# A change to a kernel

A Trainium2 kernel in Tile. Each change is traced through the code before it is run; then its result is given, and at the end why.

## The inputs

From the reference program:

~~~python
kernel_name = 'mk_cond_seq_d1_seqx_r2_8b4419'
_drawn_inputs = setup_inputs
def setup_inputs(seed: int=0):
    np.random.seed(seed)
    _w = jnp.asarray
    def _rec_inputs():
        import jax
        import jax.numpy as jnp
        _rk = jax.random.key(seed)
        x = -0.0003929 + 0.9999 * jax.random.normal(jax.random.fold_in(_rk, 1), (4, 1024, 512), jnp.float32)
        _lenS = 1024 - jax.random.randint(jax.random.fold_in(_rk, 7), (4,), 0, max(1, 1024 // 4) + 1, jnp.int32)
        _lenS2 = 1024 - jax.random.randint(jax.random.fold_in(_rk, 8), (4,), 0, max(1, 1024 // 4) + 1, jnp.int32)
        cond_256 = -0.0209273 + 1.04763 * jax.random.normal(jax.random.fold_in(_rk, 11), (4, 128), jnp.float32)
        return (x, cond_256)
    x, cond_256 = _rec_inputs()
    def _L0_cond_setup():
        import jax, jax.numpy as jnp
        import numpy as np
        EPS = 1e-06
        def act_quant(x):
            scale = 127.0 / jnp.clip(jnp.max(jnp.abs(x), axis=-1, keepdims=True), 1e-05, None)
            return jnp.clip(jnp.round(x * scale), -128.0, 127.0) / scale
        def weight_quant(w):
            scale = 1.0 / jnp.clip(jnp.mean(jnp.abs(w)), 1e-05, None)
            return jnp.clip(jnp.round(w * scale), -1.0, 1.0) / scale
        key = jax.random.key(seed)
        k0, k1, k2, k3, k4 = jax.random.split(key, 5)
        B, S, D, FF, C = (4, 2048, 512, 2048, 128)
        return {'x': jax.random.normal(k0, (B, S, D), jnp.float32), 'cond': jax.random.normal(k1, (B, C), jnp.float32), 'norm_w': jax.random.normal(k2, (D, C), jnp.float32) * 0.02, 'up_w': jax.random.normal(k3, (2 * FF, D), jnp.float32) * 0.02, 'down_w': jax.random.normal(k4, (D, FF), jnp.float32) * 0.02}
    _L0_cond_all = _L0_cond_setup()
    _L0_cond_in = {k: v for k, v in _L0_cond_all.items() if k in ('norm_w', 'up_w', 'down_w')}
    del _L0_cond_all
    return {'x': x, 'cond_256': cond_256, 'L0_cond_norm_w': _L0_cond_in['norm_w'], 'L0_cond_up_w': _L0_cond_in['up_w'], 'L0_cond_down_w': _L0_cond_in['down_w']}
def setup_inputs(seed=0):
    import zlib
    import numpy as np
    out = dict(_drawn_inputs(seed))
    spreads = {}
    factors = {}
    for name, (base, spread) in spreads.items():
        noise = np.random.default_rng([zlib.crc32(name.encode()), seed]).standard_normal(out[name].shape)
        drawn = base * np.exp(spread * noise) if base else spread * noise
        out[name] = jnp.asarray(drawn.astype(out[name].dtype))
    for name, factor in factors.items():
        out[name] = (out[name] * factor).astype(out[name].dtype)
    return out
~~~

## The kernel

This version passes the check below. Parts that the changes do not touch are left out, as marked.

~~~python
from contextlib import ExitStack
import concourse.bass as bass
import concourse.tile as tile
from concourse import bass_isa, mybir
from concourse.masks import make_identity
from concourse._compat import with_exitstack
F32 = mybir.dt.float32
F16 = mybir.dt.float16
BF16 = mybir.dt.bfloat16
I32 = mybir.dt.int32
AF = mybir.ActivationFunctionType
ALU = mybir.AluOpType
AX = mybir.AxisListType
PSUM = bass.MemoryType.PSUM
P = 128
EXPONENT = 0x7F800000
MAGIC = 1.5 * 2.0**23
EPS = 1e-6
W_UP = 2.0**12
X_UP = 2.0**8
C_ALL = 7
SX = {0: 0, 1: 1, 4: 2, 5: 3, 6: 4}
SY = {3: 0, 2: 1}
@with_exitstack
def glu_quant_kernel(
    ctx: ExitStack,
    tc: tile.TileContext,
    x: bass.AP,
    cond: bass.AP,
    norm_w: bass.AP,
    up_w: bass.AP,
    down_w: bass.AP,
    out: bass.AP,
):
    nc = tc.nc
    PE, ACT, DVE, POOL, SP = nc.tensor, nc.scalar, nc.vector, nc.gpsimd, nc.sync
    B, S, D = x.shape
    C = cond.shape[1]
    FF = down_w.shape[1]
    TOK = 512
    HALF = D // 2
    NA = TOK // P
    NK = D // P
    NJ = FF // P
    xf = x.flatten_outer_dims()
    of = out.flatten_outer_dims()
    xv = xf.rearrange("(b h a r) d -> b a r h d", b=B, h=2, a=NA)
    G = P // B
    cpool = ctx.enter_context(tc.tile_pool(name="const", bufs=1))
    sm = ctx.enter_context(tc.tile_pool(name="small", bufs=2))
    wpool = ctx.enter_context(tc.tile_pool(name="work", bufs=2))
    psum = ctx.enter_context(tc.tile_pool(name="psum", bufs=2, space=PSUM))
    ident = cpool.tile([P, P], F32, name="ident")
    make_identity(nc, ident)
    neghalf = cpool.tile([P, 4], F32, name="neghalf")
    DVE.memset(neghalf, -0.5)
    one = cpool.tile([P, 1], F32, name="one")
    DVE.memset(one, 1.0)
    ones = one.to_broadcast([P, P])
    R = cpool.tile([P, 2, NA * 2048], F32, name="R")
    M_AT = NA * C_ALL * HALF
    NSLOT = NJ + 2
    H = cpool.tile([P, NSLOT, 2, TOK], F32, name="H")
    wd = cpool.tile([P, NJ, D], BF16, name="wd")
    SXY = cpool.tile([P, 2, 7, 2, HALF], F16, name="SXY")
    s_dram = tc.dram_tile([NJ, P, 7 * 2 * HALF], F16, name="s_dram")
    rows_dram = tc.dram_tile([P, D], F32, name="rows_dram")
    def t_view(b):
        v = R[:, b % 2].bitcast(F16)[:, : NA * C_ALL * 2 * HALF]
        return v.rearrange("p (a c l k t) -> p a c l k t", a=NA, c=C_ALL, l=2, k=2)
    def q_view(b):
        v = R[:, b % 2].bitcast(BF16)
        return v.rearrange("p (h j t) -> p h j t", h=2, j=NJ)
    def m_view(b, h):
        return R[:, b % 2, M_AT + TOK * h : M_AT + TOK * (h + 1)]
    XP = R[:, 0, 0:4096].bitcast(F16)
    XP = XP.rearrange("p (l k t) -> p l k t", l=2, k=NK)
    S_more = R[:, 0, 4096 : 4096 + 7 * HALF].bitcast(F16).rearrange(
        "p (c w f) -> p c w f", c=7, w=2
    )
    A21 = R[:, 0, 6144 : 6144 + 768].bitcast(F16).rearrange("p (n w f) -> p n w f", n=3, w=2)
    def s_tile(g):
        if g >= NJ:
            return SXY[:, (g + 1) % 2]
        return S_more if g % 3 == 2 else SXY[:, g % 3]
    def h_slots(g, n=1):
        s = g % NSLOT
        return H[:, s : s + n]
    def pow2_floor(t):
        ti = t.bitcast(I32)
        DVE.tensor_scalar(ti, ti, EXPONENT, None, ALU.bitwise_and)
    def bank(tag, bufs, shape=None, name=None):
        return psum.tile(shape or [P, TOK], F32, name=name or tag, tag=tag, bufs=bufs)
    def po_bank(name, shape=None):
        return bank("po", 3, shape, name)
    condT = cpool.tile([P, B], F32, name="condT")
    scT = cpool.tile([P, NK, B], F32, name="scT")
    dx = cpool.tile([P, B], F32, name="dx")
    ux = cpool.tile([P, B], F32, name="ux")
    nw = R[:, 1, 0:512].rearrange("p (k c) -> p k c", k=NK)
    nwT = R[:, 1, 512:1024]
    cg = R[:, 1, 1024:1152].rearrange("p (b o) -> p b o", b=B)
    junk = R[:, 1, 2048:4096].rearrange("p (n d) -> p n d", d=D)
    cn = sm.tile([B, C], F32, name="cn", bufs=1)
    def cond_load():
        SP.dma_start(out=nw, in_=norm_w.rearrange("(k p) c -> p k c", p=P))
        ACT.dma_start(out=cn, in_=cond)
    def cond_prep():
        pc = bank("E", 2, [P, B], "pc")
        PE.transpose(pc, cn, ident[:B, :B])
        DVE.tensor_copy(condT, pc)
        pt = bank("E", 2, [P, D], "pt")
        for k in range(NK):
            PE.transpose(pt[:, k * P : (k + 1) * P], nw[:, k, :], ident)
        DVE.tensor_copy(nwT, pt)
        pq = bank("A", 2, [P, NK, B], "pq")
        for k in range(NK):
            PE.matmul(pq[:, k, :], nwT[:, k * P : (k + 1) * P], condT, start=True, stop=True)
        DVE.tensor_scalar(scT, pq, 1.0, None, ALU.add)
    def cond_range():
        mx = sm.tile([P, B], F32, name="mx", bufs=1)
        DVE.tensor_reduce(
            mx, scT.rearrange("p k b -> p b k"), AX.X, ALU.max, apply_absolute_value=True
        )
        pm = bank("A", 2, [B, P], "pm")
        PE.transpose(pm, mx, ident)
        d4 = sm.tile([B, 1], F32, name="d4", bufs=1)
        DVE.tensor_reduce(d4, pm, AX.X, ALU.max)
        DVE.tensor_scalar(d4, d4, 1e-30, None, ALU.max)
        pow2_floor(d4)
        dg = sm.tile([B, B], F32, name="dg", bufs=1)
        DVE.tensor_scalar(dg, ident[:B, :B], d4, 1.0 / X_UP, ALU.mult, ALU.mult)
        pd = bank("A", 2, [P, B], "pd")
        PE.matmul(pd, ones[:B, :], dg, start=True, stop=True)
        DVE.tensor_copy(dx, pd)
        DVE.reciprocal(ux, dx)
        DVE.tensor_scalar(scT[:, :, 0], scT[:, :, 0], ux[:, 0:1], None, ALU.mult)
    def cond_rows():
        DVE.tensor_copy(cg, condT.rearrange("p (b o) -> p b o", o=1).to_broadcast([P, B, G]))
        pq = po_bank("pq_rows")
        PE.matmul(pq, cg.rearrange("p b o -> p (b o)"), nwT, start=True, stop=True)
        rows = junk[:, 0]
        DVE.tensor_scalar(rows, pq, 1.0, None, ALU.add)
        SP.dma_start(out=rows_dram, in_=rows)
    def cond_load_scale(b):
        sc = wpool.tile([P, D], F32, name=f"sc_{b}", tag="sc", bufs=1)
        for n in range(P // G):
            SP.dma_start(out=sc[n * G : (n + 1) * G, :], in_=rows_dram[b * G : (b + 1) * G, :])
        return sc
    def cond_bring(b, sc):
        DVE.tensor_scalar(sc, sc, ux[:, b : b + 1], None, ALU.mult)
    sw = cpool.tile([P, NJ, 2], F32, name="sw")
    sg0 = sm.tile([P, NJ, 2], F32, name="sg_0", tag="sg")
    up_v = up_w.rearrange("(t j p) d -> j p t d", t=2, p=P)
    W_SLOT = {1: 12, 2: 13, 0: 14}
    iv = {}
    pw = {}
    def wn(j):
        return H[:, W_SLOT[j % 3]]
    def wf(j):
        return H[:, 15 + j % 2].rearrange("p t (n f) -> p (t n) f", n=2)
    sf = H[:, 17].rearrange("p t (n f) -> p (t n) f", n=2)
    def w_load(j):
        for t in (1, 0):
            SP.dma_start(out=wn(j)[:, t], in_=up_v[j][:, t])
    def w_range(j):
        am = sm.tile([P, 2], F32, name=f"wam_{j}", tag="wam")
        DVE.tensor_reduce(am, wn(j), AX.X, ALU.max, apply_absolute_value=True)
        DVE.tensor_scalar(am, am, 1e-30, None, ALU.max)
        pow2_floor(am)
        DVE.tensor_scalar(sw[:, j, :], am, 1.0 / W_UP, None, ALU.mult)
        iv[j] = sm.tile([P, 2], F32, name=f"iv_{j}", tag="iv", bufs=3)
        DVE.reciprocal(iv[j], sw[:, j, :])
        DVE.tensor_scalar(sg0[:, j, :], sw[:, j, :], dx[:, 0:1], None, ALU.mult)
    def w_scale(j):
        for t in (1, 0):
            w = wn(j)[:, t]
            POOL.tensor_scalar(w, w, iv[j][:, t : t + 1], 1.0, ALU.mult, ALU.mult)
    def w_turn(j, banks=None):
        pw[j] = banks or [po_bank(f"pw_{j}_{t}") for t in (1, 0)]
        for n, t in enumerate((1, 0)):
            for k in range(NK):
                PE.transpose(
                    pw[j][n][:, k * P : (k + 1) * P], wn(j)[:, t, k * P : (k + 1) * P], ident
                )
    def a_parts(j):
        s = s_tile(j)
        return s[:, 0:2], A21[:, j % 3], s[:, 5]
    def w_high(j):
        gate, a21, a22 = a_parts(j)
        g, v = (p.rearrange("p (n f) -> p n f", n=2) for p in pw[j])
        ACT.copy(gate[:, :, 0], g)
        ACT.copy(a21[:, 0], v[:, 0])
        ACT.copy(a22[:, 0], v[:, 1])
    def w_low(j):
        gate, a21, a22 = a_parts(j)
        g, v = (p.rearrange("p (n f) -> p n f", n=2) for p in pw[j])
        DVE.tensor_tensor(gate[:, :, 1], g, gate[:, :, 0], ALU.subtract)
        DVE.tensor_tensor(a21[:, 1], v[:, 0], a21[:, 0], ALU.subtract)
        DVE.tensor_tensor(a22[:, 1], v[:, 1], a22[:, 0], ALU.subtract)
    def w_evac(j):
        for n in range(2):
            ACT.copy(wf(j)[:, 2 * n : 2 * n + 2].rearrange("p n f -> p (n f)"), pw[j][n])
    def s_sums(j):
        a11, a12, a21, a22 = (wf(j)[:, n] for n in range(4))
        POOL.tensor_tensor(sf[:, 0], a21, a22, ALU.add)
        POOL.tensor_tensor(sf[:, 2], a11, a21, ALU.subtract)
        POOL.tensor_tensor(sf[:, 1], sf[:, 0], a11, ALU.subtract)
        POOL.tensor_tensor(sf[:, 3], a12, sf[:, 1], ALU.subtract)
    def s_parts(j):
        s = s_tile(j)
        return (s[:, 2:5], sf[:, 0:3]), (s[:, 6:7], sf[:, 3:4])
    def s_high(j):
        for s, f in s_parts(j):
            ACT.copy(s[:, :, 0], f)
    def s_low(j, eng):
        for s, f in s_parts(j):
            eng.tensor_tensor(s[:, :, 1], f, s[:, :, 0], ALU.subtract)
    def s_spill(j):
        SP.dma_start(out=s_dram[j], in_=s_tile(j).rearrange("p c w f -> p (c w f)"))
    CUT = 5 * 2 * HALF
    def s_load_x(g):
        s = s_tile(g)[:, 0:5].rearrange("p c w f -> p (c w f)")
        SP.dma_start(out=s, in_=s_dram[g % NJ, :, :CUT])
    def s_load_y(g):
        s = s_tile(g)[:, 5:7].rearrange("p c w f -> p (c w f)")
        SP.dma_start(out=s, in_=s_dram[g % NJ, :, CUT:])
    wmean = cpool.tile([P, 1], F32, name="wmean")
    wsc = cpool.tile([P, 1], F32, name="wsc")
    wsum = cpool.tile([P, 2 * NK], F32, name="wsum")
    HF = FF // 2
    ND = 2 * NK
    def d_part(n):
        return R[:, 1, n * HF : (n + 1) * HF]
    def d_load(n):
        c, u = n // 2, n % 2
        SP.dma_start(out=d_part(n), in_=down_w[c * P : (c + 1) * P, u * HF : (u + 1) * HF])
    def d_sum(n):
        jk = wpool.tile([P, HF], BF16, name=f"djk_{n}", tag="gm", bufs=1)
        ACT.activation(jk, d_part(n), AF.Abs, accum_out=wsum[:, n : n + 1])
    def d_total():
        part = sm.tile([P, 1], F32, name="wpart", bufs=1)
        DVE.tensor_reduce(part, wsum, AX.X, ALU.add)
        pm = po_bank("pmean", [P, 1])
        PE.matmul(pm, ones, part, start=True, stop=True)
        DVE.tensor_scalar(wmean, pm, 1.0 / (D * FF), 1e-5, ALU.mult, ALU.max)
        DVE.reciprocal(wsc, wmean)
    def d_round(n):
        dn = d_part(n)
        DVE.tensor_scalar(dn, dn, wsc, 1.0, ALU.mult, ALU.min)
        DVE.tensor_scalar(dn, dn, -1.0, MAGIC, ALU.max, ALU.add)
    def d_put(n):
        c, u = n // 2, n % 2
        tn = wpool.tile([P, HF], BF16, name=f"tn_{n}", tag="gm", bufs=1)
        ACT.activation(tn, d_part(n), AF.Copy, bias=-MAGIC)
        SP.dma_start_transpose(wd[:, u * NJ // 2 : (u + 1) * NJ // 2, c * P : (c + 1) * P], tn)
    def rsqrt(ssq, rs):
        DVE.tensor_scalar(ssq, ssq, 1.0 / D, EPS, ALU.mult, ALU.add)
        POOL.tensor_tensor(rs, ssq, neghalf[:, : rs.shape[-1]], ALU.pow)
    class Tokens:
        def __init__(self, b, a, at=None, nx_at=None):
            self.b, self.a = b, a
            if at is None:
                self.xn = wpool.tile([P, 2, D], F32, name=f"xn_{b}_{a}", tag="xn", bufs=1)
                self.xt = wpool.tile([P, 4, HALF], F32, name=f"xt_{b}_{a}", tag="xt", bufs=1)
            else:
                v = h_slots(at, 2)
                self.xn = v[:, 0]
                self.xt = v[:, 1].rearrange("p h (n d) -> p (h n) d", n=2)
            self.nx_at = nx_at
        def load(self):
            SP.dma_start(out=self.xn, in_=xv[self.b, self.a])
        def norm(self):
            b, a = self.b, self.a
            jk = self.xt.rearrange("p (h n) d -> p h (n d)", h=2)
            ssq = sm.tile([P, 2], F32, name=f"ssq_{b}_{a}", tag="ssq")
            self.rs = sm.tile([P, 2], F32, name=f"rs_{b}_{a}", tag="rs")
            for h in range(2):
                ACT.activation(
                    jk[:, h], self.xn[:, h], AF.Square, accum_out=ssq[:, h : h + 1]
                )
            rsqrt(ssq, self.rs)
        def scale(self, sc):
            xn, xt = self.xn, self.xt
            for h in range(2):
                if self.b == 1:
                    r = self.rs[:, h : h + 1]
                    DVE.scalar_tensor_tensor(xn[:, h], xn[:, h], r, sc, ALU.mult, ALU.mult)
                    continue
                ACT.activation(xn[:, h], xn[:, h], AF.Copy, scale=self.rs[:, h : h + 1])
                POOL.tensor_tensor(xn[:, h], xn[:, h], sc, ALU.mult)
            if self.b > 1:
                self.sums()
        def sums(self):
            xn, xt = self.xn, self.xt
            b11, b21 = xn[:, 0, :HALF], xn[:, 0, HALF:]
            b12, b22 = xn[:, 1, :HALF], xn[:, 1, HALF:]
            POOL.tensor_tensor(xt[:, 3], b22, b12, ALU.subtract)
            POOL.tensor_tensor(xt[:, 1], b12, b11, ALU.subtract)
            POOL.tensor_tensor(xt[:, 2], xt[:, 3], b11, ALU.add)
            POOL.tensor_tensor(xt[:, 0], b21, xt[:, 2], ALU.subtract)
        def parts(self):
            nx = self.nx
            return [
                (nx[:, 0:2], self.xn[:, 0].rearrange("p (c d) -> p c d", c=2)),
                (nx[:, 2:3], self.xn[:, 1:2, HALF:]),
                (nx[:, 3:7], self.xt),
            ]
        def high(self):
            if self.nx_at is None:
                self.nx = wpool.tile(
                    [P, C_ALL, 2, HALF], F16, name=f"nx_{self.b}_{self.a}", tag="nx", bufs=1
                )
            else:
                v = h_slots(self.nx_at, 2).bitcast(F16).rearrange("p s h t -> p (s h t)")
                self.nx = v[:, : C_ALL * 2 * HALF].rearrange(
                    "p (c l d) -> p c l d", c=C_ALL, l=2
                )
            for n, f in self.parts():
                ACT.copy(n[:, :, 0], f)
        def low(self, eng):
            for n, f in self.parts():
                eng.tensor_tensor(n[:, :, 1], f, n[:, :, 0], ALU.subtract)
        def turn(self):
            SP.dma_start_transpose(
                t_view(self.b)[:, self.a].rearrange("p c l k t -> p (c l k) t"),
                self.nx.rearrange("p c l d -> p (c l d)"),
            )
    TERMS = [(w, 1 - w, k) for w in (1, 0) for k in range(2)] + [(0, 0, k) for k in range(2)]
    def product(c, g, ps, start, stop):
        s = s_tile(g)[:, SX[c] if c in SX else 5 + SY[c]]
        s = s.rearrange("p w (k f) -> p w k f", k=2)
        tv = t_view(g // NJ)
        o = ps.rearrange("p (a t) -> p a t", t=P)
        for n, (w, l, k) in enumerate(TERMS):
            PE.matmul(
                o, s[:, w, k, :], tv[:, :, c, l, k, :],
                start=start and n == 0, stop=stop and n == len(TERMS) - 1,
                skip_group_check=True,
            )
    def plain(j, t, h, ps):
        gate, a21, a22 = a_parts(j)
        a = [gate[:, 0], gate[:, 1]] if t else [a21, a22]
        a = [v.rearrange("p w (k f) -> p w k f", k=2) for v in a]
        terms = [(w, 1 - w, k) for k in range(NK) for w in (1, 0)]
        high = [(0, 0, k) for k in range(NK)]
        terms = high + terms if j == 0 else terms + high
        for n, (w, l, k) in enumerate(terms):
            PE.matmul(
                ps, a[k // 2][:, w, k % 2, :], XP[:, l, k, h * TOK : (h + 1) * TOK],
                start=n == 0, stop=n == len(terms) - 1,
            )
    sg = {0: sg0}
    def gains(b):
        sg[b] = sm.tile([P, NJ, 2], F32, name=f"sg_{b}", tag="sg")
        DVE.tensor_scalar(sg[b], sw, dx[:, b : b + 1], None, ALU.mult)
    def gain(g, t):
        return sg[g // NJ][:, g % NJ, t : t + 1]
    def h_half(g, h):
        return h_slots(g)[:, 0, h]
    def nothing():
        pass
    def plain_half(j, h, between=nothing):
        pg = bank("A", 2, name=f"pg_{j}_{h}") if h else bank("B", 1, name=f"pg_{j}_{h}")
        plain(j, 1, h, pg)
        t1 = wpool.tile([P, TOK], F32, name=f"g_{j}_{h}", tag="t1")
        ACT.activation(t1, pg, AF.Gelu, scale=gain(j, 1))
        between()
        pv = bank("E", 2, name=f"pv_{j}_{h}")
        plain(j, 0, h, pv)
        DVE.scalar_tensor_tensor(h_half(j, h), pv, gain(j, 0), t1, ALU.mult, ALU.mult)
    live = {}
    def slot(g, x=nothing, y=nothing, z=nothing, middle=nothing, late=nothing):
        up = g < B * NJ
        prev = live.pop(g - 1, None)
        if up:
            cur = live[g] = {}
            cur["A"] = bank("A", 2, name=f"A_{g}")
            product(0, g, cur["A"], True, True)
            pb = bank("B", 1, name=f"B_{g}")
            ACT.copy(pb, cur["A"])
            cur["E"] = bank("E", 2, name=f"E_{g}")
            product(4, g, cur["E"], True, True)
            cur["v"] = wpool.tile([P, TOK], F32, name=f"v_{g}", tag="v")
            ACT.copy(cur["v"], cur["E"])
            product(1, g, pb, False, True)
            cur["t1"] = wpool.tile([P, TOK], F32, name=f"t1_{g}", tag="t1")
            ACT.activation(cur["t1"], pb, AF.Gelu, scale=gain(g, 1))
        if prev:
            product(3, g - 1, prev["A"], False, True)
            DVE.scalar_tensor_tensor(
                h_half(g - 1, 0), prev["A"], gain(g - 1, 0), prev["t1"], ALU.mult, ALU.mult
            )
        x()
        if up:
            product(5, g, cur["A"], False, True)
            cur["t2"] = wpool.tile([P, TOK], F32, name=f"t2_{g}", tag="t2")
# ... lines 398 to 413 left out
    def pair_max(b, i, h):
        v = h_slots(b * NJ + 2 * i, 2)[:, :, h].rearrange("p j t -> p t j")
        m = m_view(b, h)
        if i == 0:
            return [lambda: DVE.tensor_reduce(m, v, AX.X, ALU.max, apply_absolute_value=True)]
        gm = []
        def largest():
            gm.append(wpool.tile([P, TOK], F32, name=f"gm_{b}_{i}_{h}", tag="gm", bufs=1))
            DVE.tensor_reduce(gm[0], v, AX.X, ALU.max, apply_absolute_value=True)
        return [largest, lambda: DVE.tensor_tensor(m, m, gm[0], ALU.max)]
    ready = sm.tile([P, 1], F32, name="ready", bufs=1)
    DVE.memset(ready, 0.0)
    def get_ready():
        POOL.partition_all_reduce(ready, ready, P, bass_isa.ReduceOp.max)
    def am_tile(b):
        return wpool.tile([P, 2 * TOK], F32, name=f"am_{b}", tag="am", bufs=1)
    def token_max(b, h, am):
        c = slice(h * TOK, (h + 1) * TOK)
        POOL.partition_all_reduce(am[:, c], m_view(b, h), P, bass_isa.ReduceOp.max)
    def token_scale(h, am):
        c = slice(h * TOK, (h + 1) * TOK)
        yield 0.5, lambda: DVE.tensor_scalar(
            am[:, c], am[:, c], 1e-5, 1.0 / 127.0, ALU.max, ALU.mult
        )
        def part(n):
            c = slice(n * P, (n + 1) * P)
            return lambda: DVE.reciprocal(am[:, c], am[:, c])
        for n in range(h * NA, (h + 1) * NA):
            yield 0.9, part(n)
    def token_undo(am, dq, h, pd=None):
        n = slice(h * NA, (h + 1) * NA)
        if pd is None:
            pd = po_bank(f"pdq_{h}", [P, NA])
        for a in range(NA):
            c = (h * NA + a) * P
            PE.matmul(
                pd[:, a : a + 1], am[0:1, c : c + P], one[0:1, :], start=True, stop=True
            )
        DVE.reciprocal(dq[:, n], pd)
        DVE.tensor_scalar(dq[:, n], dq[:, n], wmean, None, ALU.mult)
    def grid_of(b, i, h):
        return h_slots(b * NJ + 2 * i, 2)[:, :, h], q_view(b)[:, h, 2 * i : 2 * i + 2]
    def quant_scale(b, i, h, s):
        v, _ = grid_of(b, i, h)
        r = s[:, h * TOK : (h + 1) * TOK].rearrange("p (o t) -> p o t", o=1)
        DVE.tensor_tensor(v, v, r.to_broadcast([P, 2, TOK]), ALU.mult)
    def quant_round(b, i, h):
        v, q = grid_of(b, i, h)
        DVE.tensor_scalar(q, v, MAGIC, MAGIC, ALU.add, ALU.subtract)
    def quant_up(b, i, h):
        v, _ = grid_of(b, i, h)
        ACT.activation(v, v, AF.Copy, bias=MAGIC)
    def quant_down(b, i, h):
        v, q = grid_of(b, i, h)
        ACT.activation(q, v, AF.Copy, bias=-MAGIC)
    def rows_of(b, h, a):
        r = b * S + h * TOK + a * P
        return slice(r, r + P)
    def down_load(b, h, a):
        xr = wpool.tile([P, D], F32, name=f"xr_{b}_{h}_{a}", tag="xr")
        SP.dma_start(out=xr, in_=xf[rows_of(b, h, a), :])
        return xr
    def down_mm(b, h, a, po, js):
        q = q_view(b)
        for j in js:
            PE.matmul(
                po, q[:, h, j, a * P : (a + 1) * P], wd[:, j, :],
                start=j == 0, stop=j == NJ - 1,
            )
    def down_end(b, h, a, po, xr, dq):
        n = h * NA + a
        DVE.scalar_tensor_tensor(xr, po, dq[:, n : n + 1], xr, ALU.mult, ALU.add)
        SP.dma_start(out=of[rows_of(b, h, a), :], in_=xr)
    start_t = sm.tile([P, 1], F32, name="start_t", bufs=1)
    ACT.activation(start_t, neghalf[:, 0:1], AF.Gelu)
    X0 = H[:, 4:8].rearrange("p s h d -> p (s h) d")
    def first_load(h):
        for i in range(2):
            n = 4 * h + 2 * i
            SP.dma_start(
                out=X0[:, n : n + 2],
                in_=xf[n * P : (n + 2) * P, :].rearrange("(s p) d -> p s d", p=P),
            )
    ssq0 = sm.tile([P, 8], F32, name="ssq0", bufs=1)
    rs0 = sm.tile([P, 8], F32, name="rs0", bufs=1)
    def first_sums(n):
        ACT.activation(junk[:, n % 4], X0[:, n], AF.Square, accum_out=ssq0[:, n : n + 1])
        DVE.scalar_tensor_tensor(
            junk[:, (n + 1) % 4], X0[:, n + 1], 1.0, X0[:, n + 1], ALU.mult, ALU.mult,
            accum_out=ssq0[:, n + 1 : n + 2],
        )
    def first_norm(n):
        rsqrt(ssq0[:, n : n + 2], rs0[:, n : n + 2])
    def first_scale(n):
        ACT.activation(X0[:, n], X0[:, n], AF.Copy, scale=rs0[:, n : n + 1])
        POOL.tensor_scalar(
            X0[:, n + 1], X0[:, n + 1], rs0[:, n + 1 : n + 2], 1.0, ALU.mult, ALU.mult
        )
    def first_turn(h, pts):
        for k in range(NK):
            for n in range(NA):
                PE.transpose(
                    pts[k][:, n * P : (n + 1) * P], X0[:, 4 * h + n, k * P : (k + 1) * P], ident
                )
    def first_split(h, k, pt):
        c = slice(h * TOK, (h + 1) * TOK)
        hi = XP[:, 0, k, c]
        ACT.activation(hi, pt, AF.Copy, scale=scT[:, k, 0:1])
        DVE.scalar_tensor_tensor(XP[:, 1, k, c], pt, scT[:, k, 0:1], hi, ALU.mult, ALU.subtract)
    first_load(0)
    cond_load()
    w_load(0)
    first_load(1)
    w_load(1)
    w_load(2)
    cond_prep()
    for n in (0, 2):
        first_sums(n)
        first_norm(n)
    cond_range()
    for n in (0, 2):
        first_scale(n)
    pts = [po_bank(f"ptx_0_{k}") for k in range(3)] + [bank("B", 1, name="ptx_0_3")]
    first_turn(0, pts)
    w_range(0)
    w_scale(0)
    w_turn(0, [bank("E", 2, name=f"pw_0_{t}") for t in (1, 0)])
    for k in range(NK):
        first_split(0, k, pts[k])
        if k == 1:
            w_high(0)
    w_low(0)
    for n in (4, 6):
        first_sums(n)
        first_norm(n)
    for n in (4, 6):
        first_scale(n)
    w_range(1)
    w_scale(1)
    def first_slots():
        pts = [po_bank(f"ptx_1_{k}") for k in range(3)] + [bank("B", 1, name="ptx_1_3")]
        first_turn(1, pts)
        w_evac(0)
        for k in range(NK):
            first_split(1, k, pts[k])
        w_turn(1)
        w_high(1)
        w_low(1)
        w_evac(1)
        w_range(2)
        w_scale(2)
        cond_rows()
    D_LOAD = {0: (4, 5), 1: (6, 7), 2: (0, 1), 3: (2, 3)}
    D_SUM = {1: (4, 5), 2: (6, 7), 3: (0, 1), 4: (2, 3)}
    D_ROUND = {5 + n: n for n in range(ND)}
    PAIRS = {3: [(0, 0), (0, 1)], 4: [(1, 0), (1, 1)], 14: [(6, 0), (6, 1)]}
    for n in range(8):
        PAIRS[6 + n] = [(2 + n // 2, n % 2)]
    TOKENS = {6: 0, 8: 1, 10: 2, 12: 3}
    toks = {}
    def first_batch(j, sc):
        if j == 0:
            w_load(3)
        elif j + 4 < NJ:
            w_load(j + 4)
        for n in D_LOAD.get(j, ()):
            d_load(n)
        if j in TOKENS:
            t = toks[j] = toks[j + 1] = Tokens(1, TOKENS[j])
            t.load()
        if j - 2 in TOKENS:
            toks[j - 2].turn()
        t = toks.get(j)
        odd = t is not None and j not in TOKENS
        if j and j + 1 < NJ:
            s_sums(j + 1)
        if odd:
            t.sums()
        if j and j + 3 < NJ:
            w_range(j + 3)
            w_scale(j + 3)
        plain_half(j, 0)
        if j == 0:
            first_slots()
            w_load(4)
        for i, h in PAIRS.get(j, ()):
            for f in pair_max(0, i, h):
                f()
        if j and j + 1 < NJ:
            s_high(j + 1)
            s_low(j + 1, POOL)
            s_spill(j + 1)
        if j + 2 < NJ:
            w_turn(j + 2)
            w_high(j + 2)
            w_low(j + 2)
            if j:
                w_evac(j + 2)
        plain_half(j, 1)
        if t and not odd:
            t.norm()
        if j == 0:
            w_range(3)
            w_scale(3)
            for n in range(2):
                s_sums(n)
                s_high(n)
                s_low(n, POOL)
                s_spill(n)
            w_evac(2)
        if t and not odd:
            t.scale(sc)
        for n in D_SUM.get(j, ()):
            d_sum(n)
        if j == 4:
            d_total()
        if j - 1 in D_ROUND:
            d_put(D_ROUND[j - 1])
        if odd:
            t.high()
            t.low(DVE)
        if j in D_ROUND:
            d_round(D_ROUND[j])
        if j in (NJ - 3, NJ - 1):
            s_load_x(NJ + (j - NJ + 3) // 2)
            s_load_y(NJ + (j - NJ + 3) // 2)
    first_batch(0, None)
    ctx.enter_context(tc.manual_schedule())
    for j in range(1, NJ):
        if j == 4:
            sc = cond_load_scale(1)
            cond_bring(1, sc)
        first_batch(j, sc if j >= 4 else None)
    PIECES = [
        (0, 0), (0, 1), (1, 0), (1, 1), (2, 0), (3, 0), (4, 0), (5, 0), (6, 0), (2, 1), (7, 0),
        (3, 1), (4, 1), (5, 1), (6, 1), (7, 1),
    ]
    BY_VECTOR = {(0, 0), (0, 1), (1, 0), (4, 0), (6, 0), (7, 0), (7, 1)}
    DOWN = {7: 1, 8: 1, 9: 1, 10: 1, 11: 2, 12: 2}
    SLOT_US = 9.07
    TILE_US = 3.45
    OWN_US = 3.0
    class Filler:
        def __init__(self):
            self.items = []
        def add(self, slot, cost, f, due=None):
            self.items.append((slot, cost, f, due))
        def run(self, now, budget):
            n = 0
            while n < len(self.items):
                slot, cost, f, due = self.items[n]
                assert due is None or now <= due, (now, due)
                if slot > now or (cost > budget and due != now):
                    n += 1
                    if slot <= now:
# ... lines 669 to 672 left out
                f(now)
            return budget
    AFTER = {"x": "y", "y": "z"}
    def after(now, n=1):
        j, p = now
        for _ in range(n):
            j, p = (j, AFTER[p]) if p in AFTER else (j + 1, "x")
        return j, p
    def add_pair(dve, act, b, i, h, at, then=None):
        steps = pair_max(b, i, h)
        for n, f in enumerate(steps):
            def go(now, f=f, last=n == len(steps) - 1):
                f()
                if last and then:
                    then(now)
            dve.add(at, 1.25 if n == 0 else 0.72, go)
    def add_pieces(dve, act, b, s, pieces, at):
        for i, h in pieces:
            slot = min(2 * i + 2, 6 if h == 0 else 8)
            def go(now, i=i, h=h, slot=slot):
                quant_scale(b, i, h, s)
                if (i, h) in BY_VECTOR:
                    quant_round(b, i, h)
                else:
                    act.add(after(now), 1.05, lambda now: quant_up(b, i, h), (slot, "y"))
                    act.add(after(now), 1.05, lambda now: quant_down(b, i, h), (slot, "y"))
            cost = 1.29 + (0.8 if (i, h) in BY_VECTOR else 0)
            dve.add(at, cost, go, (slot, "z" if (i, h) in BY_VECTOR else "x"))
    state = {}
    for b in range(1, B):
        dve, act = Filler(), Filler()
        gains(b)
        am = am_tile(b - 1)
        dq = state[b - 1] = sm.tile([P, 2 * NA], F32, name=f"dq_{b}", tag="dq")
# ... lines 707 to 732 left out
                def make(a=a, at=at, nx_at=nx_at, b=b):
                    toks[a] = Tokens(b + 1, a, at, nx_at)
                    toks[a].load()
# ... lines 736 to 757 left out
            def run(p):
                nonlocal left
                for f, _ in steps.get((j, p), ()):
                    f()
                if p == "x":
                    cap = min(left, 3.9 - mine["x"][0] - (0 if downs else mine["y"][0]))
                    left -= cap - dve.run((j, p), cap)
                elif p == "z":
                    left = dve.run((j, p), left)
                if p != "z":
                    act.run((j, p), act_left[p] - mine[p][1])
            def middle():
                for h, a in downs:
                    pos.append(po_bank(f"po_{b}_{h}_{a}"))
                    down_mm(b - 1, h, a, pos[-1], range(NJ))
            def late():
                for (h, a), xr, po in zip(downs, xrs, pos):
                    down_end(b - 1, h, a, po, xr, dq)
# ... lines 776 to 789 left out
    am = am_tile(b)
    dq = sm.tile([P, 2 * NA], F32, name="dq_end", tag="dq")
    last = NJ // 2 - 1
    old = [(n // NA, n % NA) for n in range(2 * NA)]
    XO = SXY.rearrange("p s c w f -> p (s c w f)").bitcast(F32)
    OLD_AT = {2: 1792, 3: 2304, 4: 2816, 5: 0, 6: 512}
    old_x = {}
    def old_load(n):
        if n in OLD_AT:
            xr = XO[:, OLD_AT[n] : OLD_AT[n] + D]
            SP.dma_start(out=xr, in_=xf[rows_of(b - 1, *old[n]), :])
        else:
            xr = down_load(b - 1, *old[n])
        old_x[n] = xr
    def old_tile(n):
        h, a = old[n]
        name = f"po_{b}_{h}_{a}"
        po = bank({3: "E", 5: "A", 7: "E"}[n], 2, name=name) if n in (3, 5, 7) else po_bank(name)
        down_mm(b - 1, h, a, po, range(NJ))
        return lambda: down_end(b - 1, h, a, po, old_x[n], state[b - 1])
# ... lines 810 to 812 left out
    def half_max(h):
        for f in pair_max(b, last, h):
            f()
        token_max(b, h, am)
    def first_half():
        half_max(0)
        ends.append(old_tile(1))
    slot(B * NJ, x=first_half, z=lambda: half_max(1))
    def half_steps(h):
        for _, f in token_scale(h, am):
            yield f
        for i in range(NJ // 2):
            yield lambda i=i: quant_scale(b, i, h, am)
            if i % 3 == 2:
                yield lambda i=i: quant_round(b, i, h)
            else:
                def rounds(i=i):
                    quant_up(b, i, h)
                    quant_down(b, i, h)
                yield rounds
    XR = R[:, (b - 1) % 2, 0 : 2 * NA * D].rearrange("p (n d) -> p n d", d=D)
    def last_loads():
        for n in range(2 * NA):
            SP.dma_start(out=XR[:, n], in_=xf[rows_of(b, n // NA, n % NA), :])
# ... lines 837 to 873 left out
_INS = ["x", "cond_256", "L0_cond_norm_w", "L0_cond_up_w", "L0_cond_down_w"]
_OUTS = [((4, 1024, 512), "float32")]
def kernel(**inputs):
# ... lines 877 to 883 left out
    for name in _INS:
        a = _np.ascontiguousarray(inputs[name])
        arrays[f"in_{name}_dram"] = a
        args.append(nc.dram_tensor(f"in_{name}_dram", a.shape, _mybir.dt.from_np(a.dtype), kind="ExternalInput").ap())
    for i, (shape, dtype) in enumerate(_OUTS):
        dt = _mybir.dt.from_np(_np.dtype(dtype))
        args.append(nc.dram_tensor(f"out_{i}_dram", shape, dt, kind="ExternalOutput").ap())
# ... lines 891 to 896 left out
~~~

## The check

Each version is built for the chip and then run in the instruction-level simulator with its race detector on. The run must end, and the outputs must be finite and agree with the reference within bounds. A version can fail by a data race, a semaphore race, a deadlock, NaN or inf, wrong values, a read of memory that it has not written, or a refusal by the build. The simulator fills memory that was never written with NaN and refuses most reads of bytes that still belong to an earlier tile. Tile gives a tile its slot at its first write; tiles of one tag take their slots in the order in which the code first writes them, while other ready work may be reordered; a deadlock over slots is found when the kernel is built. The race detector takes semaphore waits and drains, with what follows from them, as order. Queue order serves between TensorE's matmuls and transposes, except in the row-tile case below; on another engine it does not order a compute instruction's write after an earlier compute instruction's read, whatever the distance. It also counts as data races, when nothing orders them, two engines on one PSUM bank and 32-partition quadrant, reads included; two matmuls from different row tiles of one tiling mode into one bank and quadrant; and two Pool instructions in which different Q7 cores both read or both write the same 16 partitions, the cores being counted from each operand's start partition. A wait on an engine's compute instruction covers its earlier compute instructions. Most reads of SBUF or PSUM bytes last written under another tensor's name are refused, padding included.

## Change 1, to the kernel above

~~~diff
--- before.py
+++ after.py
@@ -51,7 +51,6 @@
     wpool = ctx.enter_context(tc.tile_pool(name="work", bufs=2))
     psum = ctx.enter_context(tc.tile_pool(name="psum", bufs=2, space=PSUM))
     ident = cpool.tile([P, P], F32, name="ident")
-    make_identity(nc, ident)
     neghalf = cpool.tile([P, 4], F32, name="neghalf")
     DVE.memset(neghalf, -0.5)
     one = cpool.tile([P, 1], F32, name="one")
@@ -64,6 +63,14 @@
     wd = cpool.tile([P, NJ, D], BF16, name="wd")
     SXY = cpool.tile([P, 2, 7, 2, HALF], F16, name="SXY")
     s_dram = tc.dram_tile([NJ, P, 7 * 2 * HALF], F16, name="s_dram")
+    eye_dram = tc.dram_tile([P * (P + 1)], F32, name="eye_dram")
+    eye = H[:, 8, 0, : P + 1]
+    DVE.memset(eye, 0.0)
+    DVE.memset(eye[:, 0:1], 1.0)
+    warm = H[:, 9, 0].bitcast(F16)[:, :TOK]
+    DVE.memset(warm, 0.0)
+    ACT.dma_start(out=eye_dram.rearrange("(p c) -> p c", p=P), in_=eye)
+    ACT.dma_start(out=ident, in_=eye_dram[: P * P].rearrange("(p c) -> p c", p=P))
     rows_dram = tc.dram_tile([P, D], F32, name="rows_dram")
     def t_view(b):
         v = R[:, b % 2].bitcast(F16)[:, : NA * C_ALL * 2 * HALF]
@@ -104,7 +111,7 @@
     cn = sm.tile([B, C], F32, name="cn", bufs=1)
     def cond_load():
         SP.dma_start(out=nw, in_=norm_w.rearrange("(k p) c -> p k c", p=P))
-        ACT.dma_start(out=cn, in_=cond)
+        SP.dma_start(out=cn, in_=cond)
     def cond_prep():
         pc = bank("E", 2, [P, B], "pc")
         PE.transpose(pc, cn, ident[:B, :B])
@@ -112,18 +119,21 @@
         pt = bank("E", 2, [P, D], "pt")
         for k in range(NK):
             PE.transpose(pt[:, k * P : (k + 1) * P], nw[:, k, :], ident)
-        DVE.tensor_copy(nwT, pt)
+        ACT.copy(nwT, pt)
+    def cond_scale():
         pq = bank("A", 2, [P, NK, B], "pq")
         for k in range(NK):
             PE.matmul(pq[:, k, :], nwT[:, k * P : (k + 1) * P], condT, start=True, stop=True)
         DVE.tensor_scalar(scT, pq, 1.0, None, ALU.add)
-    def cond_range():
+    def cond_largest():
         mx = sm.tile([P, B], F32, name="mx", bufs=1)
         DVE.tensor_reduce(
             mx, scT.rearrange("p k b -> p b k"), AX.X, ALU.max, apply_absolute_value=True
         )
         pm = bank("A", 2, [B, P], "pm")
         PE.transpose(pm, mx, ident)
+        return pm
+    def cond_range(pm):
         d4 = sm.tile([B, 1], F32, name="d4", bufs=1)
         DVE.tensor_reduce(d4, pm, AX.X, ALU.max)
         DVE.tensor_scalar(d4, d4, 1e-30, None, ALU.max)
@@ -163,22 +173,27 @@
     def w_load(j):
         for t in (1, 0):
             SP.dma_start(out=wn(j)[:, t], in_=up_v[j][:, t])
-    def w_range(j):
-        am = sm.tile([P, 2], F32, name=f"wam_{j}", tag="wam")
-        DVE.tensor_reduce(am, wn(j), AX.X, ALU.max, apply_absolute_value=True)
+    def w_range(j, t0=0, t1=2):
+        t = slice(t0, t1)
+        am = sm.tile([P, 2], F32, name=f"wam_{j}_{t0}", tag="wam")[:, t]
+        DVE.tensor_reduce(am, wn(j)[:, t], AX.X, ALU.max, apply_absolute_value=True)
         DVE.tensor_scalar(am, am, 1e-30, None, ALU.max)
         pow2_floor(am)
-        DVE.tensor_scalar(sw[:, j, :], am, 1.0 / W_UP, None, ALU.mult)
-        iv[j] = sm.tile([P, 2], F32, name=f"iv_{j}", tag="iv", bufs=3)
-        DVE.reciprocal(iv[j], sw[:, j, :])
+        DVE.tensor_scalar(sw[:, j, t], am, 1.0 / W_UP, None, ALU.mult)
+        if j not in iv:
+            iv[j] = sm.tile([P, 2], F32, name=f"iv_{j}", tag="iv", bufs=3)
+        DVE.reciprocal(iv[j][:, t], sw[:, j, t])
+    def w_gain(j):
         DVE.tensor_scalar(sg0[:, j, :], sw[:, j, :], dx[:, 0:1], None, ALU.mult)
-    def w_scale(j):
-        for t in (1, 0):
+    def w_scale(j, ts=(1, 0), eng=POOL):
+        for t in ts:
             w = wn(j)[:, t]
-            POOL.tensor_scalar(w, w, iv[j][:, t : t + 1], 1.0, ALU.mult, ALU.mult)
-    def w_turn(j, banks=None):
-        pw[j] = banks or [po_bank(f"pw_{j}_{t}") for t in (1, 0)]
-        for n, t in enumerate((1, 0)):
+            eng.tensor_scalar(w, w, iv[j][:, t : t + 1], 1.0, ALU.mult, ALU.mult)
+    def w_turn(j, banks=None, ts=(1, 0)):
+        if j not in pw:
+            pw[j] = banks or [po_bank(f"pw_{j}_{t}") for t in (1, 0)]
+        for t in ts:
+            n = 1 - t
             for k in range(NK):
                 PE.transpose(
                     pw[j][n][:, k * P : (k + 1) * P], wn(j)[:, t, k * P : (k + 1) * P], ident
@@ -186,18 +201,22 @@
     def a_parts(j):
         s = s_tile(j)
         return s[:, 0:2], A21[:, j % 3], s[:, 5]
-    def w_high(j):
+    def w_high(j, ts=(1, 0)):
         gate, a21, a22 = a_parts(j)
         g, v = (p.rearrange("p (n f) -> p n f", n=2) for p in pw[j])
-        ACT.copy(gate[:, :, 0], g)
-        ACT.copy(a21[:, 0], v[:, 0])
-        ACT.copy(a22[:, 0], v[:, 1])
-    def w_low(j):
+        if 1 in ts:
+            ACT.copy(gate[:, :, 0], g)
+        if 0 in ts:
+            ACT.copy(a21[:, 0], v[:, 0])
+            ACT.copy(a22[:, 0], v[:, 1])
+    def w_low(j, ts=(1, 0)):
         gate, a21, a22 = a_parts(j)
         g, v = (p.rearrange("p (n f) -> p n f", n=2) for p in pw[j])
-        DVE.tensor_tensor(gate[:, :, 1], g, gate[:, :, 0], ALU.subtract)
-        DVE.tensor_tensor(a21[:, 1], v[:, 0], a21[:, 0], ALU.subtract)
-        DVE.tensor_tensor(a22[:, 1], v[:, 1], a22[:, 0], ALU.subtract)
+        if 1 in ts:
+            DVE.tensor_tensor(gate[:, :, 1], g, gate[:, :, 0], ALU.subtract)
+        if 0 in ts:
+            DVE.tensor_tensor(a21[:, 1], v[:, 0], a21[:, 0], ALU.subtract)
+            DVE.tensor_tensor(a22[:, 1], v[:, 1], a22[:, 0], ALU.subtract)
     def w_evac(j):
         for n in range(2):
             ACT.copy(wf(j)[:, 2 * n : 2 * n + 2].rearrange("p n f -> p (n f)"), pw[j][n])
@@ -344,7 +363,7 @@
         a = [v.rearrange("p w (k f) -> p w k f", k=2) for v in a]
         terms = [(w, 1 - w, k) for k in range(NK) for w in (1, 0)]
         high = [(0, 0, k) for k in range(NK)]
-        terms = high + terms if j == 0 else terms + high
+        terms = high + terms if j < 2 else terms + high
         for n, (w, l, k) in enumerate(terms):
             PE.matmul(
                 ps, a[k // 2][:, w, k % 2, :], XP[:, l, k, h * TOK : (h + 1) * TOK],
@@ -484,16 +503,15 @@
         n = h * NA + a
         DVE.scalar_tensor_tensor(xr, po, dq[:, n : n + 1], xr, ALU.mult, ALU.add)
         SP.dma_start(out=of[rows_of(b, h, a), :], in_=xr)
+    ctx.enter_context(tc.manual_schedule())
     start_t = sm.tile([P, 1], F32, name="start_t", bufs=1)
     ACT.activation(start_t, neghalf[:, 0:1], AF.Gelu)
     X0 = H[:, 4:8].rearrange("p s h d -> p (s h) d")
-    def first_load(h):
-        for i in range(2):
-            n = 4 * h + 2 * i
-            SP.dma_start(
-                out=X0[:, n : n + 2],
-                in_=xf[n * P : (n + 2) * P, :].rearrange("(s p) d -> p s d", p=P),
-            )
+    def first_load(n):
+        SP.dma_start(
+            out=X0[:, n : n + 2],
+            in_=xf[n * P : (n + 2) * P, :].rearrange("(s p) d -> p s d", p=P),
+        )
     ssq0 = sm.tile([P, 8], F32, name="ssq0", bufs=1)
     rs0 = sm.tile([P, 8], F32, name="rs0", bufs=1)
     def first_sums(n):
@@ -502,67 +520,105 @@
             junk[:, (n + 1) % 4], X0[:, n + 1], 1.0, X0[:, n + 1], ALU.mult, ALU.mult,
             accum_out=ssq0[:, n + 1 : n + 2],
         )
-    def first_norm(n):
-        rsqrt(ssq0[:, n : n + 2], rs0[:, n : n + 2])
-    def first_scale(n):
-        ACT.activation(X0[:, n], X0[:, n], AF.Copy, scale=rs0[:, n : n + 1])
-        POOL.tensor_scalar(
-            X0[:, n + 1], X0[:, n + 1], rs0[:, n + 1 : n + 2], 1.0, ALU.mult, ALU.mult
+    def rsqrt_newton(t, y):
+        z = sm.tile([P, NA], F32, name="newton", bufs=1)
+        DVE.tensor_scalar(t, t, 1.0 / D, EPS, ALU.mult, ALU.add)
+        DVE.tensor_scalar(
+            y.bitcast(I32), t.bitcast(I32), 0x7FFFFFFF, 1, ALU.bitwise_xor, ALU.logical_shift_right
         )
-    def first_turn(h, pts):
+        DVE.tensor_scalar(y, y, 1.31 * 2.0**62, None, ALU.mult)
+        for _ in range(3):
+            DVE.tensor_tensor(z, y, y, ALU.mult)
+            DVE.scalar_tensor_tensor(z, z, -0.5, t, ALU.mult, ALU.mult)
+            DVE.scalar_tensor_tensor(y, z, 1.5, y, ALU.add, ALU.mult)
+    def first_scale(n, eng):
+        r = rs0[:, n : n + 1]
+        if eng is ACT:
+            ACT.activation(X0[:, n], X0[:, n], AF.Copy, scale=r)
+        else:
+            eng.tensor_scalar(X0[:, n], X0[:, n], r, 1.0, ALU.mult, ALU.mult)
+    def first_turn(n, pts):
         for k in range(NK):
-            for n in range(NA):
-                PE.transpose(
-                    pts[k][:, n * P : (n + 1) * P], X0[:, 4 * h + n, k * P : (k + 1) * P], ident
-                )
-    def first_split(h, k, pt):
+            c = (n % NA) * P
+            PE.transpose(pts[k][:, c : c + P], X0[:, n, k * P : (k + 1) * P], ident)
+    def first_high(h, k, pt):
         c = slice(h * TOK, (h + 1) * TOK)
-        hi = XP[:, 0, k, c]
-        ACT.activation(hi, pt, AF.Copy, scale=scT[:, k, 0:1])
-        DVE.scalar_tensor_tensor(XP[:, 1, k, c], pt, scT[:, k, 0:1], hi, ALU.mult, ALU.subtract)
+        ACT.activation(XP[:, 0, k, c], pt, AF.Copy, scale=scT[:, k, 0:1])
+    def first_low(h, k, pt):
+        c = slice(h * TOK, (h + 1) * TOK)
+        DVE.scalar_tensor_tensor(
+            XP[:, 1, k, c], pt, scT[:, k, 0:1], XP[:, 0, k, c], ALU.mult, ALU.subtract
+        )
+    def keep_warm(n):
+        pz = bank("A", 2, name="pz")
+        for i in range(n):
+            PE.matmul(pz, warm[:, :P], warm, start=True, stop=True)
     first_load(0)
     cond_load()
+    first_load(2)
     w_load(0)
-    first_load(1)
+    first_load(4)
     w_load(1)
+    first_load(6)
     w_load(2)
-    cond_prep()
+    keep_warm(10)
     for n in (0, 2):
         first_sums(n)
-        first_norm(n)
-    cond_range()
-    for n in (0, 2):
-        first_scale(n)
-    pts = [po_bank(f"ptx_0_{k}") for k in range(3)] + [bank("B", 1, name="ptx_0_3")]
-    first_turn(0, pts)
-    w_range(0)
-    w_scale(0)
-    w_turn(0, [bank("E", 2, name=f"pw_0_{t}") for t in (1, 0)])
-    for k in range(NK):
-        first_split(0, k, pts[k])
-        if k == 1:
-            w_high(0)
-    w_low(0)
+    cond_prep()
+    keep_warm(2)
+    rsqrt_newton(ssq0[:, 0:4], rs0[:, 0:4])
+    cond_scale()
+    keep_warm(2)
+    pm = cond_largest()
+    ptx = [po_bank(f"ptx_0_{k}") for k in range(3)] + [bank("B", 1, name="ptx_0_3")]
+    w_range(0, 1, 2)
+    for n in range(NA):
+        first_scale(n, ACT)
+    cond_range(pm)
+    for n in range(NA):
+        first_turn(n, ptx)
+    w_scale(0, (1,), DVE)
+    w_turn(0, [bank("E", 2, name=f"pw_0_{t}") for t in (1, 0)], (1,))
+    first_high(0, 0, ptx[0])
+    w_high(0, (1,))
+    w_low(0, (1,))
+    first_low(0, 0, ptx[0])
+    w_range(0, 0, 1)
+    w_scale(0, (0,))
+    w_gain(0)
+    for k in range(1, NK):
+        first_high(0, k, ptx[k])
+        first_low(0, k, ptx[k])
+    w_turn(0, ts=(0,))
+    w_high(0, (0,))
+    w_low(0, (0,))
+    w_range(1)
+    w_gain(1)
+    w_scale(1)
     for n in (4, 6):
         first_sums(n)
-        first_norm(n)
-    for n in (4, 6):
-        first_scale(n)
-    w_range(1)
-    w_scale(1)
-    def first_slots():
-        pts = [po_bank(f"ptx_1_{k}") for k in range(3)] + [bank("B", 1, name="ptx_1_3")]
-        first_turn(1, pts)
-        w_evac(0)
-        for k in range(NK):
-            first_split(1, k, pts[k])
-        w_turn(1)
-        w_high(1)
-        w_low(1)
-        w_evac(1)
-        w_range(2)
-        w_scale(2)
-        cond_rows()
+    w_evac(0)
+    plain_half(0, 0)
+    rsqrt(ssq0[:, 4:8], rs0[:, 4:8])
+    for n in range(4, 8):
+        first_scale(n, ACT if n % 2 else POOL)
+    w_turn(1)
+    w_high(1)
+    w_low(1)
+    w_evac(1)
+    w_load(3)
+    plain_half(1, 0)
+    ptx = [po_bank(f"ptx_1_{k}") for k in range(3)] + [bank("B", 1, name="ptx_1_3")]
+    for n in range(NA, 2 * NA):
+        first_turn(n, ptx)
+    for k in range(NK):
+        first_high(1, k, ptx[k])
+        first_low(1, k, ptx[k])
+    w_load(4)
+    w_range(2)
+    w_gain(2)
+    w_scale(2)
+    plain_half(0, 1)
     D_LOAD = {0: (4, 5), 1: (6, 7), 2: (0, 1), 3: (2, 3)}
     D_SUM = {1: (4, 5), 2: (6, 7), 3: (0, 1), 4: (2, 3)}
     D_ROUND = {5 + n: n for n in range(ND)}
@@ -572,9 +628,7 @@
     TOKENS = {6: 0, 8: 1, 10: 2, 12: 3}
     toks = {}
     def first_batch(j, sc):
-        if j == 0:
-            w_load(3)
-        elif j + 4 < NJ:
+        if j + 4 < NJ:
             w_load(j + 4)
         for n in D_LOAD.get(j, ()):
             d_load(n)
@@ -585,21 +639,19 @@
             toks[j - 2].turn()
         t = toks.get(j)
         odd = t is not None and j not in TOKENS
-        if j and j + 1 < NJ:
+        if j + 1 < NJ:
             s_sums(j + 1)
         if odd:
             t.sums()
-        if j and j + 3 < NJ:
+        if j + 3 < NJ:
             w_range(j + 3)
+            w_gain(j + 3)
             w_scale(j + 3)
         plain_half(j, 0)
-        if j == 0:
-            first_slots()
-            w_load(4)
         for i, h in PAIRS.get(j, ()):
             for f in pair_max(0, i, h):
                 f()
-        if j and j + 1 < NJ:
+        if j + 1 < NJ:
             s_high(j + 1)
             s_low(j + 1, POOL)
             s_spill(j + 1)
@@ -607,26 +659,16 @@
             w_turn(j + 2)
             w_high(j + 2)
             w_low(j + 2)
-            if j:
-                w_evac(j + 2)
+            w_evac(j + 2)
         plain_half(j, 1)
+        if j == 5:
+            d_total()
         if t and not odd:
             t.norm()
-        if j == 0:
-            w_range(3)
-            w_scale(3)
-            for n in range(2):
-                s_sums(n)
-                s_high(n)
-                s_low(n, POOL)
-                s_spill(n)
-            w_evac(2)
         if t and not odd:
             t.scale(sc)
         for n in D_SUM.get(j, ()):
             d_sum(n)
-        if j == 4:
-            d_total()
         if j - 1 in D_ROUND:
             d_put(D_ROUND[j - 1])
         if odd:
@@ -637,9 +679,40 @@
         if j in (NJ - 3, NJ - 1):
             s_load_x(NJ + (j - NJ + 3) // 2)
             s_load_y(NJ + (j - NJ + 3) // 2)
-    first_batch(0, None)
-    ctx.enter_context(tc.manual_schedule())
-    for j in range(1, NJ):
+    for n in D_LOAD[0] + D_LOAD[1]:
+        d_load(n)
+    s_sums(0)
+    s_high(0)
+    s_low(0, POOL)
+    s_spill(0)
+    cond_rows()
+    w_turn(2)
+    w_high(2)
+    w_low(2)
+    plain_half(1, 1)
+    w_load(5)
+    w_range(3)
+    w_gain(3)
+    w_scale(3)
+    s_sums(1)
+    s_high(1)
+    s_low(1, POOL)
+    s_spill(1)
+    w_evac(2)
+    w_turn(3)
+    s_sums(2)
+    s_high(2)
+    s_low(2, POOL)
+    s_spill(2)
+    w_high(3)
+    w_low(3)
+    w_evac(3)
+    w_range(4)
+    w_gain(4)
+    w_scale(4)
+    for n in D_SUM[1]:
+        d_sum(n)
+    for j in range(2, NJ):
         if j == 4:
             sc = cond_load_scale(1)
             cond_bring(1, sc)
~~~

### Trace

1. The hunks in order.
   - `make_identity` goes. `ident` now comes from `eye` (H slot 8) through `eye_dram`, with two DMAs on ACT. `warm` (H slot 9) is zeroed.
   - `cn` is loaded on SP. The cond helpers are split, and the `nwT` copy moves to ACT.
   - `w_range`, `w_scale`, `w_turn`, `w_high` and `w_low` take halves. `w_gain` is split out.
   - `plain` puts the high terms first for j < 2.
   - `manual_schedule` is entered earlier.
   - `first_load`, `first_scale` and `first_turn` are indexed by n. `rsqrt_newton` and `keep_warm` (tag A) are new.
   - The prologue is rewritten. `first_batch` runs from j = 2, its j == 0 branches go, and `d_total` moves to j == 5.

2. Identity. Row p of `eye` is 129 elements with a one at column 0, so `eye_dram` holds ones at 129q. `ident[p, c]` reads offset 128p+c. That equals 129q for q = p, c = p. With q = p+1, c would be p+129, and with q = p-1 it would be negative. The diagonal is exact. The read ends at 16383 and the store fills 0..16511, so each byte read is written. Does queue order have to hold the second DMA back? The Trainium skill says two DMAs through the same engine are not ordered and that only the completion semaphore is; here `eye_dram` is a tracked `dram_tile`, so the wait follows from the RAW on it, as for `rows_dram`.

3. H slots 8 and 9. X0 takes slots 4..7, `wn` 12..14, `wf` 15 and 16, `sf` 17. `h_half(8, 0)` writes slot 8 at j = 8, long after the transfers. `warm` spans 512 F16 elements, all zeroed, inside a 512-word F32 row. `warm[:, :P]` by `warm` gives [128, 512], one bank of fp32. No overlap.

4. Tag A, two buffers, in order of first write: pz (10 matmuls), pz, pq, pz, pm, pd. The slots are likely 0, 1, 0, 1, 0, 1. `pd` is then a K = 4 matmul placed where the last pz, with K = 128 and no reader, was written. Could queue order fail across row tiles? `pd` needs `dg`, which needs `d4`, which DVE reduces from `pm`. That reduce waits on the `pm` transpose, which PE issues after the pz matmuls, and a wait covers earlier ones. The chain orders them.

5. Tag E, two buffers: pc, pt, pw_0_1, pw_0_0, then pv_0_0. pc ends with the DVE copy to `condT`, pt with `ACT.copy(nwT, pt)`. pw_0 last serves `w_evac(0)`, which stands before `plain_half(0, 0)`. With program order fixed, no first write waits on a later release.

6. Tags po (three buffers) and B (one).
   - ptx_0 takes three po and B, and ends at `first_low(0, 3, ...)`; `pg_0_0` then takes B.
   - `w_turn(1)` takes two po, freed by `w_evac(1)`. `plain_half(1, 0)` takes B and frees it at its Gelu. ptx_1 then takes three po and B, freed by the `first_low(1, k)` loop.
   - `cond_rows` takes one po. `w_turn(2)` takes two, freed at `w_evac(2)`, which precedes `w_turn(3)`. `w_evac(3)` precedes batch 2.
   
   No cycle appears.

7. Halves. `w_range(0, 1, 2)` writes `am[:, 1:2]`, `sw[:, 0, 1:2]` and `iv[0][:, 1:2]`; `w_scale(0, (1,), DVE)` reads only that `iv` column. `w_range(0, 0, 1)` takes a second wam tile (two buffers) and, since `0 in iv`, the same iv tile. `w_turn(0, ts=(0,))` keeps `pw[0]` and uses n = 1, and `w_high(0, (0,))` reads only v. `w_gain(0)` comes after both ranges and after `cond_range`, so `dx` and both columns exist. Gains follow for 1, 2, 3, 4, and batches 2..12 give 5..15. All sixteen rows are covered.

8. Weight buffers. `w_load(3)` reuses slot 14 after both halves of `w_turn(0)`; `w_load(4)` reuses 12 after `w_turn(1)`; `w_load(5)` reuses 13 after `w_turn(2)`. Batch 2 loads 6 into 14 after `w_turn(3)`, ranges 5 and turns 4. Batch 12 ranges 15. No value is replaced before its use.

9. Split weights. `wf(0)` in slot 15 is read by `s_sums(0)` before `w_evac(2)`. `wf(1)` in 16 is read by `s_sums(1)` before `w_evac(3)`. `wf(2)` is read by `s_sums(2)` before batch 2 evacuates 4. `sf` is consumed by `s_high`/`s_low` before each next `s_sums`. `w_high(3)` overwrites SXY 0 and `A21[0]` after `plain_half(0, 1)` and `s_spill(0)`; `w_high(4)` overwrites SXY 1 after `plain_half(1, 1)` and `s_spill(1)`. Spills 0, 1 and 2 are in the prologue and batches 2..14 spill 3..15. Every row is stored.

10. Activations. `first_sums(0)` and `(2)` fill `ssq0` columns 0..3, and 4 and 6 fill 4..7. `rsqrt` over four columns fits `neghalf`, which is [P, 4]. XP for h = 0 has k = 0 and then 1..3 before `plain_half(0, 0)`; h = 1 is done before `plain_half(0, 1)`. `scT` is scaled in `cond_range(pm)` before any `first_high`. `first_turn` with n outside writes every 128-column block of each ptx bank; transposes overwrite, so bit clearing does not hurt.

11. Newton values. For t = 1 the bits are 0x3F800000; the xor gives 0x407FFFFF and the shift 0x203FFFFF, about 1.5·2^-63. Times 1.31·2^62 this is 0.98. For t = 2 the seed is 0.655 against 0.707, an error of -7.4 %. Three steps of -1.5e² give about 0.8 %, 1e-4 and 1.5e-8. `(z + 1.5) * y` with z = -0.5·y²·t is the right step. Does 0x7FFFFFFF survive as an immediate, not being an fp32 value? The Trainium skill, on DVE raw-bit mode, says an immediate is a raw 32-bit pattern there, and both operations are bitwise, so the pattern stands.

12. R half 1. `nw`, `nwT` and `cg` lie in 0..1151 and junk in 2048..4095. The early `d_load` of 4..7 covers 4096..8191. Parts 0 and 1 load at j = 2, after `cond_rows`; parts 2 and 3 at j = 3, after the rows DMA, which Tile orders. Sums: 4 and 5 in the prologue, 6 and 7 at j = 2, 0 and 1 at 3, 2 and 3 at 4. `d_total` at 5 then sees all eight columns, and `d_round(0)` stands later in batch 5. `wsc` is ready.

13. Engines and banks. POOL gets only SBUF operands in the new calls. ACT and DVE both read ptx and pw banks, which Tile serializes as same-bank accesses within a tensor. `H`, `R` and `SXY` keep their tensor names, so no cross-name read arises.

14. Weighing. No step left a fault. The riskiest new access is the reload of `ident` from `eye_dram`, closed by the tracked DRAM tile; after it come the xor immediate and the one-dimensional `dram_tile`, for which no refusal is known. The forecast is a pass.

Verdict before the run: it passes the check (chance of passing: 82 in 100).

### Result

The version passed the check.

## Why change 1 passed

A near version deadlocked:

~~~text
DeadlockException: Deadlock detected!
Tile pv_0_0_273 (needed by I-274, InstMatmult from kernel.py::368) is waiting for a slot of tag 'E' of pool 'psum' (bufs=2); all of that tag's slots are held by pw_0_0_213, pw_0_1_212.
If the tiles on a line above must be live at the same time, raise bufs= for their tag or give some of them another tag.
  line 957, in kernel: with _tile.TileContext(nc) as tc:
~~~

From that version to this one:

~~~diff
--- before.py
+++ after.py
@@ -598,4 +598,5 @@
     for n in (4, 6):
         first_sums(n)
+    w_evac(0)
     plain_half(0, 0)
     rsqrt(ssq0[:, 4:8], rs0[:, 4:8])
@@ -605,4 +606,5 @@
     w_high(1)
     w_low(1)
+    w_evac(1)
     w_load(3)
     plain_half(1, 0)
@@ -617,5 +619,4 @@
     w_gain(2)
     w_scale(2)
-    w_evac(0)
     plain_half(0, 1)
     D_LOAD = {0: (4, 5), 1: (6, 7), 2: (0, 1), 3: (2, 3)}
@@ -689,5 +690,4 @@
     w_high(2)
     w_low(2)
-    w_evac(1)
     plain_half(1, 1)
     w_load(5)
@@ -701,7 +701,14 @@
     w_evac(2)
     w_turn(3)
+    s_sums(2)
+    s_high(2)
+    s_low(2, POOL)
+    s_spill(2)
     w_high(3)
     w_low(3)
     w_evac(3)
+    w_range(4)
+    w_gain(4)
+    w_scale(4)
     for n in D_SUM[1]:
         d_sum(n)
~~~

The place that could most easily break is the order of `w_evac(0)` against `plain_half(0, 0)`. Tag E has two buffers. `w_turn(0, ...)` gives both to pw_0_1 and pw_0_0, and the last reader of both is `w_evac(0)`, which copies each `pw[j][n]` to `wf(0)`. `plain_half(0, 0)` first writes pv_0_0 in the same tag.

In the passing version `w_evac(0)` stands directly before `plain_half(0, 0)`, under `manual_schedule`, so both slots can come free. In the near version it stood before `plain_half(0, 1)`, after the need. The message names exactly this: pv_0_0 waits on tag E, "held by pw_0_0_213, pw_0_1_212".

The deciding rule is slot counting at first write, taken from the task's check and the message.

By the code, the near version had a second cycle, not run: `w_evac(1)` came after the first writes of ptx_1, which needs three po banks while pw_1 held two of the three. The passing version evacuates before `w_load(3)`.

The message shows nothing about the added `s_spill(2)` and `w_range(4)`. By the code, row 2 of `s_dram` would otherwise stay unwritten and `w_turn(4)` would take unscaled weights. Not run.

The trace in hindsight. Step 5 decided it: it lists pc, pt, pw_0_1, pw_0_0, pv_0_0 for two buffers and closes on `w_evac(0)` before `plain_half(0, 0)`, the very line the near version lacked there. Step 6 closes the matching po risk with `w_evac(1)` before ptx_1, step 7 counts the gain of row 4 correctly, and step 9 counts the spill of row 2 correctly. Step 14 rested on a guess, that "no refusal is known" for the one-dimensional `dram_tile` and the xor immediate. The pass settles both for the build and the simulator, not for the chip.

To carry over. When a manually scheduled prologue is reordered, list each PSUM tag's tiles by first write and confirm that the last reader of every held slot stands before the next first write that needs it.
